# A change to a kernel

A Trainium2 kernel in raw Bass. Each change is traced through the code before it is run; then its result is given, and at the end why.

## The inputs

From the reference program:

~~~python
kernel_name = 'mk_adaln_attn_ffn_d2_seqx_r8_2f8465'
~~~

The reference program's inputs, by name, type and shape:

~~~text
x: float32 [16, 128, 128]
itok_B_0_7: int32 [16]
fside_Bx2_0: float32 [16, 2]
condB_angle: float32 [16]
condB_zX: float32 [16]
condB_zY: float32 [16]
condB_zR: float32 [16]
itok_B_0_2: int32 [16]
L0_cond_weight: float32 [8, 128, 128]
L0_cond_bias: float32 [8, 128]
L0_attn_W_key: float32 [16, 128, 64]
L0_attn_W_query: float32 [16, 128, 64]
L0_attn_W_values: float32 [16, 128, 64]
L0_attn_W_output: float32 [16, 64, 128]
L0_attn_Bias_key: float32 [16, 64]
L0_attn_Bias_query: float32 [16, 64]
L0_attn_Bias_values: float32 [16, 64]
L0_attn_Bias_output: float32 [128]
L0_ffn_Wqkv: float32 [6, 128, 3072]
L0_ffn_q_scale: float32 [6, 64]
L0_ffn_k_scale: float32 [6, 64]
L0_ffn_Wo: float32 [6, 1024, 128]
L0_ffn_ln_g: float32 [6, 128]
L0_ffn_ln_b: float32 [6, 128]
L0_ffn_W1: float32 [6, 128, 682]
L0_ffn_b1: float32 [6, 682]
L0_ffn_W2: float32 [6, 341, 128]
L0_ffn_b2: float32 [6, 128]
L1_attn_Wq: float32 [128, 128]
L1_attn_Wk: float32 [128, 128]
L1_attn_Wv: float32 [128, 256]
L1_attn_Wg: float32 [128, 256]
L1_attn_Wgk1: float32 [128, 16]
L1_attn_Wgk2: float32 [16, 128]
L1_attn_bgk2: float32 [128]
L1_attn_Wo: float32 [256, 128]
L1_attn_rms_w: float32 [64]
L1_cond2_expert_wi: float32 [4, 128, 512]
L1_cond2_expert_wo: float32 [4, 512, 128]
L1_cond2_share_wi: float32 [3, 128, 512]
L1_cond2_share_wo: float32 [3, 512, 128]
L1_cond2_gate_vecs: float32 [3, 4]
L1_cond2_gate_w1: float32 [512, 128]
L1_cond2_gate_w2: float32 [128, 4]
L1_ffn_Wg: float32 [128, 8]
L1_ffn_bg: float32 [8]
L1_ffn_W1: float32 [8, 128, 128]
L1_ffn_b1: float32 [8, 128]
L1_ffn_W2: float32 [8, 128, 128]
L1_ffn_b2: float32 [8, 128]
~~~

## The kernel

This version passes the check below. Parts that the changes do not touch are left out, as marked.

~~~python
from contextlib import ExitStack
import numpy as np
import concourse.bass as bass
from concourse import mybir
F32 = mybir.dt.float32
BF16 = mybir.dt.bfloat16
I32 = mybir.dt.int32
ALU = mybir.AluOpType
ACT = mybir.ActivationFunctionType
AX = mybir.AxisListType
B = 16
P = 128
N = B * P
HALF = P // 2
CH = 4
CW = CH * P
NCH = B // CH
HEADS, HD = 16, 64
GROUPS = 4
GH = HEADS // GROUPS
GV = GH * HD
TICKS = B * GROUPS
DEPTH = 6
LOCAL = DEPTH * TICKS
WINDOW = 32
INNER = int(P * 4 * 2 / 3)
FCH = [(0, P), (P, P), (2 * P, INNER - 2 * P)]
# ... lines 28 to 33 left out
SIDE, WIN = 16, 32
# ... lines 35 to 37 left out
RG_GROUPS = 2 * TILES
# ... lines 39 to 51 left out
TYPES, F, FJ, NEXP = 3, 512, 4, 7
PAIRS, JOBS, MJOBS = B // 2, 5 * B, NCH * 8
ME = 8
M_FIRST = 62
GLA_AHEAD, GLA_LENGTH = 4, 25
# ... lines 57 to 69 stand in the diff
SPANS = ((0, 0, BAND), (WINDOW, BAND, BAND + WINDOW), (BAND, BAND + WINDOW, P))
BLOCKS = ((0, 0), (0, WINDOW), (WINDOW, 2 * WINDOW), (2 * WINDOW, 3 * WINDOW))
R_CB, R_LNG, R_LNB, R_B2, R_MB1, R_GK, R_BO = 0, 8, 14, 20, 26, 34, 35
R_B1 = 36
R_QK = R_B1 + 6 * DEPTH
R_BV = R_QK + 4 * GROUPS
ROWS = R_BV + HEADS * HD // P
RG_PHASE = 4 + len(TWO_PI)
RG_CONST = 2 + TILES + SIDE + B + 1 + 3 * SIDE
class Semaphores:
    def __init__(self, sem):
# ... lines 81 to 97 left out
        self.xs_ready = sem("xs_ready")
# ... lines 99 to 124 left out
        self.rg_consts = sem("rg_consts")
# ... lines 126 to 197 left out
class AttentionSemaphores:
    def __init__(self, sem):
        self.qk_ready = sem("attn_qk_ready")
        self.v_ready = sem("attn_v_ready")
# ... lines 202 to 205 left out
        self.normed = sem("attn_normed")
# ... lines 207 to 210 left out
        self.qkT_moved = sem("attn_qkT_moved")
        self.sc_ready = sem("attn_sc_ready")
        self.kept = sem("attn_kept")
        self.negmax_ready = sem("attn_negmax_ready")
        self.exp_ready = sem("attn_exp_ready")
        self.rec_ready = sem("attn_rec_ready")
        self.pT_ready = sem("attn_pT_ready")
        self.pT_moved = sem("attn_pT_moved")
        self.v_moved = sem("attn_v_moved")
        self.v_spread = [sem(f"attn_v_spread{i}") for i in range(2)]
        self.o_ready = sem("attn_o_ready")
        self.p_scaled = sem("attn_p_scaled")
        self.oT_moved = sem("attn_oT_moved")
        self.y_ready = sem("attn_y_ready")
# ... lines 225 to 227 left out
def build(nc, d, out):
    with ExitStack() as ctx:
        def sb(name, shape, dt=F32):
            return ctx.enter_context(nc.sbuf_tensor(name, shape, dt))
        def sem(name):
            return ctx.enter_context(nc.semaphore(name))
        bank = [ctx.enter_context(nc.psum_tensor(f"bank{i}", [P, 512], F32)) for i in range(6)]
        scores = ctx.enter_context(nc.psum_tensor("scores", [P, 2, 512], F32))
        qk_ps = bank[0:2]
        sc_ps = scores[:, :, 0:2 * P]
        cond_ps, y_ps = bank[2][:, 0:P], bank[2][:, P:2 * P]
        pT_ps = bank[3]
        v_ps = bank[4][:, 0:GV]
# ... lines 241 to 247 stand in the diff
        ident16 = sb("ident16", [P, P], BF16)
        local_mask = sb("local_mask", [P, BAND], BF16)
        causal_mask = sb("causal_mask", [P, P], BF16)
        fill = sb("fill", [P, 2 * P])
        ropec = sb("ropec", [P, 2, HD])
        ropes = sb("ropes", [P, 2, HD])
# ... lines 254 to 259 left out
        wqk = sb("wqk", [P, GROUPS, 2, GV])
        wv = sb("wv", [P, HEADS * HD])
        wo = sb("wo", [P, HEADS * HD // P, P])
# ... lines 263 to 266 left out
        subject = sb("subject", [1, B], I32)
        l0_biases = sb("l0_biases", [P, GROUPS * 2 * GV])
# ... lines 269 to 275 stand in the diff
        rs = [sb(f"rs{i}", [P, 8]) for i in range(2)]
        qn_pair = sb("qn_pair", [P, 2, 512])
# ... lines 278 to 282 left out
        qr_pair = sb("qr_pair", [P, 2, 512])
        qr = [qr_pair[:, i, :] for i in range(2)]
# ... lines 285 to 290 stand in the diff
        rec = [sb(f"rec{i}", [P, GH]) for i in range(2)]
        pT = [sb(f"pT{i}", [P, 512]) for i in range(2)]
        on = [sb(f"on{i}", [P, GV]) for i in range(2)]
        oT = [sb(f"oT{i}", [P, HEADS * HD]) for i in range(2)]
# ... lines 295 to 299 left out
        step = sb("step", [P, 3, B])
        shift = sb("shift", [P, B, 2])
# ... lines 302 to 307 left out
        rg_flat = [p[:, :, :, :, :].rearrange("p h j t u -> p (h j t u)") for p in rg_prod_sb]
        ys = [rg_flat[0][:, 7 * CW + i * P:7 * CW + (i + 1) * P] for i in range(2)]
        rg_u = [rg_flat[0][:, i * 2 * CW:(i + 1) * 2 * CW].rearrange("p (i n) -> p i n", i=2) for i in range(2)]
        rg_hx = [t[:, :, :].rearrange("p i n -> p (i n)") for t in (qn_pair, t1_pair)]
        rg_hy = [t[:, :, :].rearrange("p i n -> p (i n)") for t in (t2_pair, qr_pair)]
        rg_slope = [q[:, :].rearrange("p (i n) -> p i n", i=2) for q in sq + pT]
        rg_zero = rg_flat[1][:, 0:RG_SIZE // P // 5]
        rg_images = nc.dram_tensor("rg_images", (RG_SIZE,), F32, kind="Internal").ap()
        xf = [sb(f"xf{i}", [P, CW]) for i in range(2)]
        xc, xq, xn = [rg_flat[0][:, 4 * CW + i * CW:5 * CW + i * CW] for i in range(3)]
# ... lines 318 to 324 stand in the diff
        diffuse = sb("diffuse", [P, 3, B])
        lap = sb("lap", [P, P])
# ... lines 327 to 331 left out
        restart = sb("restart", [P, CW])
# ... lines 333 to 344 left out
        e_spare = rg_win[:, :, :, :].rearrange("p b g w -> p (b g w)")
# ... lines 346 to 364 left out
        e_h = [rg_flat[0][:, (4 + i) * CW:(5 + i) * CW] for i in range(2)]
        e_out = [rg_flat[1][:, i * 8 * P:(i + 1) * 8 * P] for i in range(2)]
        m_w1, m_w2 = wv, wo[:, :, :].rearrange("p c e -> p (c e)")
# ... lines 368 to 373 stand in the diff
        m_g, m_h = t2, qn
        def up_of(e):
            return e_up_w[:, e * F:(e + 1) * F] if e < 4 else share_up[:, (e - 4) * F:(e - 3) * F]
        def down_of(e):
            return e_down_w[:, e * F:(e + 1) * F].rearrange("p (j e) -> p j e", j=FJ) if e < 4 \
# ... lines 379 to 384 left out
        def over(ap, shape, axis):
            return ap.unsqueeze(axis).to_broadcast(shape)
        def live(t):
            return 0 <= t < LOCAL
        @block.sync
        def _(sp):
            sp.dma_start(xin, d["x"].rearrange("b t f -> t b f")).then_inc(s.x_loaded, 16)
            sp.dma_start(ident[:, :], d["c_ident"]).then_inc(s.const_loaded, 16)
# ... lines 393 to 436 left out
            def load_attention(src_qkv):
# ... lines 438 to 440 left out
                sp.dma_start(wv[:, :], src_qkv[:, 2 * HEADS * HD:3 * HEADS * HD]).then_inc(s.wqkv_loaded, 16)
# ... lines 442 to 462 left out
            sp.wait_ge(a.v_ready, TICKS)
            load_attention(d["L0_ffn_Wqkv"][0])
            sp.wait_ge(a.y_ready, B)
# ... lines 466 to 485 left out
            sp.dma_start(m_gate[:, :], d["L1_ffn_Wg"]).then_inc(s.m_loaded, 16)
            sp.dma_start(m_gate_b[:, :], d["L1_ffn_bg"].partition_broadcast(P)).then_inc(s.m_loaded, 16)
# ... lines 488 to 504 stand in the diff
                l, g = (t + 1) // TICKS + 1, (t + 1) % TICKS - TICKS + GROUPS
                if g >= 0 and l < DEPTH:
                    sp.wait_ge(a.v_ready, TICKS + t + 2)
                    sp.wait_ge(s.wqkv_loaded, 16 * 12 + 128 * (l - 1) + 64 + 16 * g)
# ... lines 509 to 517 stand in the diff
                l = t // TICKS
                if l and l < DEPTH and t % TICKS == LOAD_UP:
# ... lines 520 to 522 left out
                if l and l < DEPTH and t % TICKS == LOAD_DOWN:
                    sp.wait_ge(s.lf_y, l * NCH)
                    load_down(d["L0_ffn_W2"][l])
            sp.wait_ge(a.y_ready, B + LOCAL)
# ... lines 527 to 530 left out
            for c in range(NCH):
                sp.wait_ge(s.out_ready, c + 1)
                sp.dma_start(out[CH * c:CH * (c + 1)].rearrange("b t f -> t b f"),
                             ZT[:, c * CW:(c + 1) * CW].rearrange("p (b f) -> p b f", b=CH)).then_inc(s.out_stored, 16)
# ... lines 535 to 543 left out
        def pe_causal(pe):
# ... lines 545 to 552 left out
            def queries(t):
# ... lines 554 to 556 left out
                if t >= 2:
                    pe.wait_ge(a.qkT_moved, t - 1)
# ... lines 559 to 561 left out
                mm.then_inc(a.qk_ready, 1)
            def turn_probs(t):
                pe.wait_ge(a.p_scaled, t + 1)
                if t:
                    pe.wait_ge(a.pT_moved, t)
# ... lines 567 to 569 left out
            def values(t):
# ... lines 571 to 574 left out
            def score(t):
                pe.wait_ge(a.qkT_moved, t + 1)
                if t:
                    pe.wait_ge(a.kept, t)
                st = qkT[t % 2]
                for r in range(2):
                    pe.matmul(sc_ps[:, r, :].rearrange("p (a k) -> p a k", a=2), ident16[:, :],
                              over(causal_mask[:, :], [P, 2, P], 1), start=True, stop=False, skip_group_check=True)
                for pair in range(2):
                    for r in range(2):
                        mm = pe.matmul(sc_ps[:, r, pair * P:(pair + 1) * P],
                                       st[r * HD:(r + 1) * HD, pair * P:(pair + 1) * P],
                                       st[r * HD:(r + 1) * HD, (2 + pair) * P:(3 + pair) * P],
                                       start=False, stop=True, skip_group_check=True)
                mm.then_inc(a.sc_ready, 1)
            def attend(t):
                pe.wait_ge(a.pT_moved, t + 1)
                pe.wait_ge(a.v_moved, t + 1)
                if t:
                    pe.wait_ge(a.oT_moved, t)
                for h in range(GH):
                    at, row, col = (h % 2 * 2 + h // 2) * P, h % 2 * HD, h // 2 * P
                    mm = pe.matmul(oT_ps[row:row + HD, col:col + P], vt[t % GROUPS][:, h * HD:(h + 1) * HD],
                                   pT[t % 2][:, at:at + P], start=True, stop=True)
                mm.then_inc(a.o_ready, 1)
            def project(b):
                pe.wait_ge(a.oT_moved, GROUPS * (b + 1))
                pe.wait_ge(s.ys_ready, min(b + 3, B))
                for c in range(8):
                    mm = pe.matmul(y_ps, wo[:, c, :], oT[b % 2][:, c * P:(c + 1) * P], start=(c == 0), stop=(c == 7))
                mm.then_inc(a.y_ready, 1)
# ... lines 606 to 632 left out
        def dve_causal(dve):
            def move_queries(t):
# ... lines 635 to 638 left out
                bias = cols[:, R_QK:R_QK + 4 * GROUPS].rearrange("p (i g c) -> p i g c", i=2, g=GROUPS)[:, :, g, :]
# ... lines 640 to 642 left out
            def inverse(t):
                dve.wait_ge(a.exp_ready, t + 1)
                if t >= 2:
                    dve.wait_ge(a.p_scaled, t - 1)
                dve.reciprocal(rec[t % 2][:, :], sums[t % 2][:, :]).then_inc(a.rec_ready, 1)
            def maximum(t):
                dve.wait_ge(a.sc_ready, t + 1)
                if t >= 2:
                    dve.wait_ge(a.exp_ready, t - 1)
                filled = t1[t % 2][:, :]
                dve.scalar_tensor_tensor(filled.rearrange("p (r n) -> p r n", r=2), sc_ps, HD ** -0.5,
                                         over(fill[:, :], [P, 2, 2 * P], 1), ALU.mult, ALU.max).then_inc(a.kept, 1)
                dve.wait_ge(a.kept, t + 1)
                dve.tensor_reduce(negmax[t % 2][:, :].rearrange("p (r a) -> p r a", r=2),
                                  filled.rearrange("p (r a k) -> p r a k", r=2, a=2), AX.X, ALU.max,
                                  negate=True).then_inc(a.negmax_ready, 1)
            def add(b):
                dve.wait_ge(a.y_ready, b + 1)
                at = slice(b * P, (b + 1) * P)
                dve.scalar_tensor_tensor(XT[:, at], y_ps, cols[:, R_BO:R_BO + 1], XT[:, at], ALU.add, ALU.add)\
                    .then_inc(a.added, 1)
# ... lines 664 to 679 left out
        def act_causal(act):
# ... lines 681 to 691 left out
            def probs(t):
# ... lines 693 to 696 left out
                for h in range(GH):
                    ex = act.activation(pr[t % 2][:, h * P:(h + 1) * P], t1[t % 2][:, h * P:(h + 1) * P], ACT.Exp,
                                        bias=negmax[t % 2][:, h:h + 1], scale=1.0,
# ... lines 700 to 784 left out
        def pe_images(pe):
            def cut(k):
# ... lines 787 to 790 left out
                for u in range(2):
# ... lines 792 to 794 left out
                    for half in range(2):
                        g = 2 * (2 * step + u) + half
                        at = (2 * u + half) * SIDE * SIDE
# ... lines 798 to 803 left out
            def place(k):
# ... lines 805 to 809 left out
                for j in range(part * SIDE // RG_STEPS, (part + 1) * SIDE // RG_STEPS):
                    for half in range(2):
                        for two in range(2):
                            rows_ = slice(two * HALF, (two + 1) * HALF)
                            to = (2 * half + two) * WIN
# ... lines 815 to 825 left out
        def dve_images(dve):
            def hats(k):
# ... lines 828 to 832 left out
                for m in range(3):
                    col = b * RG_GROUPS + 4 * step + m
# ... lines 835 to 860 left out
        def act_images(act):
            def hats(k):
# ... lines 863 to 867 left out
                for m in range(4):
                    col = b * RG_GROUPS + 4 * step + m
# ... lines 870 to 876 left out
                act.activation(rg_hy[k % 2][:, 3 * SIDE * SIDE:], rg_slope[b % SLOPES][:, 1, :], ACT.Abs,
                               bias=rg_from[:, 1, col:col + 1]).then_inc(s.rg_yabs_last, 1)
# ... lines 879 to 887 left out
        def pool_slopes(pool, b):
# ... lines 889 to 892 left out
            if b == 2:
                pool.wait_ge(a.o_ready, TICKS)
# ... lines 895 to 935 left out
        def ffn_step(u):
            c, step = divmod(u - FFN_FIRST, FFN_EVERY)
            return (c, step) if 0 <= c < DEPTH * NCH else (None, None)
# ... lines 939 to 950 stand in the diff
            step_no = [0 if part == 0 else 4 + TYPES]
            def ordered(ins):
# ... lines 953 to 956 left out
            if part == 0:
                dve.wait_ge(s.e_loaded, 16 * 9)
                ordered(dve.tensor_reduce(typem[:, :], tw, AX.X, ALU.max))
                ordered(dve.tensor_tensor(tw, tw, over(typem[:, :], [P, TYPES, 4], 2), ALU.subtract))
# ... lines 961 to 969 left out
            ordered(dve.tensor_tensor(tw, tw, over(typem[:, :], [P, TYPES, 4], 2), ALU.mult))
            by_type = pick[:, :].rearrange("p (b t) -> p b t", b=B)
            for i in range(2):
                ordered(dve.tensor_tensor(by_type, is_type[:, :, :], over(typew[:, i:i + 11:5], [P, B, TYPES], 1),
                                          ALU.mult))
                dve.tensor_reduce(type_scale[:, :, i], by_type, AX.X, ALU.add).then_inc(s.e_typed, 1)
                dve.wait_ge(s.e_typed, i + 1)
        def pe_local(pe):
            def turn_probs(t, u):
                pe.wait_ge(a.p_scaled, TICKS + t + 1)
# ... lines 980 to 986 stand in the diff
                if g == 0:
                    pe.wait_ge(s.xs_ready, 2 * b + 2)
                if l:
# ... lines 990 to 996 stand in the diff
                pe.wait_ge(a.qkT_moved, TICKS + t)
                for c in range(4):
                    mm = pe.transpose(turn_ps[:, c * P:(c + 1) * P], qr[t % 2][:, c * P:(c + 1) * P], ident[:, :])
                mm.then_inc(a.qkT_ready, 1)
            def project(t):
                l, b, g = t // TICKS, t // GROUPS, t % GROUPS
                pe.wait_ge(a.oT_moved, TICKS + t + 1)
                pe.wait_ge(s.wo_loaded, 32 + (64 * (l - 1) + 16 * (g + 1) if l else 0))
                if g == 0:
                    pe.wait_ge(a.added, B + b)
                for c in range(2):
# ... lines 1008 to 1054 stand in the diff
                if step == F_MEAN:
                    pe.wait_ge(s.lf_shifted, 2 * (c + 1))
                    if c:
# ... lines 1058 to 1098 left out
            pe.wait_ge(s.wqkv_loaded, 16 * 12)
            def slot(u):
                if live(u - L_QKV):
# ... lines 1102 to 1113 stand in the diff
                c = ffn_last(u)
                if c is not None:
# ... lines 1116 to 1126 stand in the diff
            return slot
        def dve_local(dve):
            def tables(l):
# ... lines 1130 to 1138 left out
            def ffn(c, step):
# ... lines 1140 to 1161 left out
                if 0 <= j < 3:
                    w, col = FCH[j][1], R_B1 + DEPTH * (3 + j) + l
# ... lines 1164 to 1169 left out
                if 0 <= j < 3:
                    w, col = FCH[j][1], R_B1 + DEPTH * j + l
# ... lines 1172 to 1177 left out
            def state(c):
                l, at = c // NCH, slice(c % NCH * CW, (c % NCH + 1) * CW)
# ... lines 1180 to 1182 left out
            def add(t):
                if live(t) and t % GROUPS == GROUPS - 1:
                    b = t // GROUPS
                    dve.wait_ge(a.y_ready, B + t + 1)
                    at = slice(b % B * P, (b % B + 1) * P)
                    dve.tensor_tensor(ZT[:, at], yl_ps, ZT[:, at], ALU.add).then_inc(a.added, 1)
# ... lines 1189 to 1197 left out
            def cosines(t):
                if live(t):
# ... lines 1200 to 1202 left out
                    dve.wait_ge(a.normed, t + 1)
                    if t >= 2:
                        dve.wait_ge(a.qr_ready, t - 1)
                    dve.tensor_tensor(t1[t % 2][:, :].rearrange("p (i h e) -> p i h e", i=2, h=GH),
                                      qn[t % 2][:, :].rearrange("p (i h e) -> p i h e", i=2, h=GH),
                                      over(tabc[l % 2][:, :, :], [P, 2, GH, HD], 2), ALU.mult).then_inc(a.roped_c, 1)
            def inverse(t):
                if live(t):
                    dve.wait_ge(a.exp_ready, TICKS + t + 1)
                    dve.wait_ge(a.p_scaled, TICKS + t - 1)
                    dve.reciprocal(rec[t % 2][:, :], sums[t % 2][:, :]).then_inc(a.rec_ready, 1)
            def normed(t):
                if live(t):
                    dve.wait_ge(a.rs_ready, t + 1)
                    if t >= 2:
                        dve.wait_ge(a.roped_c, t - 1)
                        dve.wait_ge(a.roped_s, t - 1)
                    dve.tensor_tensor(heads(qn[t % 2][:, :]), heads(qk_ps[t % 2][:, :]),
                                      over(rs[t % 2][:, :], [P, 8, HD], 2), ALU.mult).then_inc(a.normed, 1)
            def summed(t):
                if live(t):
                    dve.wait_ge(a.squared, t + 1)
                    if t >= 2:
                        dve.wait_ge(a.clamped, t - 1)
                    dve.tensor_reduce(ss[t % 2][:, :, 0], heads(sq[t % 2][:, :]), AX.X, ALU.add).then_inc(a.summed, 1)
                    if t >= 2:
# ... lines 1229 to 1257 stand in the diff
                if c is not None:
                    ffn(c, step)
                c = ffn_last(u - 1)
                if c is not None:
# ... lines 1262 to 1293 stand in the diff
        def act_local(act):
            def shift(to, of, edge):
                act.copy(to[0:HALF, :], of[0:HALF, :]).then_inc(edge, 1)
                lag = lambda ap: ap.rearrange("p (b t) -> p b t", t=P)
                act.copy(lag(to[HALF:P, :])[:, :, 1:P], lag(of[HALF:P, :])[:, :, 0:P - 1]).then_inc(edge, 1)
            def ffn(c, step):
                if step == F_SHIFT:
# ... lines 1301 to 1303 left out
                    shift(xf[c % 2], ZT[:, c % NCH * CW:(c % NCH + 1) * CW], s.lf_shifted)
# ... lines 1305 to 1309 left out
                if step == F_GELU:
                    for j in range(3):
                        w = FCH[j][1]
# ... lines 1313 to 1358 stand in the diff
                if live(u) and u % GROUPS == 0:
# ... lines 1360 to 1385 stand in the diff
                    l = t // TICKS
                    if t % TICKS == 0:
                        pool.wait_ge(s.tables_ready, 3 * l + 3)
                    pool.wait_ge(a.normed, t + 1)
                    if t >= 2:
                        pool.wait_ge(a.qr_ready, t - 1)
                    pool.tensor_tensor(t2[t % 2][:, :].rearrange("p (i h f e) -> p i h f e", i=2, h=GH, f=2),
                                       qn[t % 2][:, :].rearrange("p (i h f e) -> p i h f e", i=2, h=GH, f=2)
                                       [:, :, :, ::-1, :],
                                       over(tabs[l % 2][:, :, :].rearrange("p i (f e) -> p i f e", f=2),
                                            [P, 2, GH, 2, HD // 2], 2), ALU.mult).then_inc(a.roped_s, 1)
                t = u - L_QKV
                if live(t):
                    pool.wait_ge(a.clamped, t + 1)
                    if t >= 2:
                        pool.wait_ge(a.normed, t - 1)
                    pool.tensor_tensor(rs[t % 2][:, :], ssc[t % 2][:, :], neg_half[:, 0:8], ALU.pow)\
                        .then_inc(a.rs_ready, 1)
                c, step = ffn_step(u - 1)
                if step == F_VAR:
                    pool.wait_ge(s.lf_vareps, c + 1)
                    if c:
                        pool.wait_ge(s.lf_spread, c)
                    pool.tensor_tensor(xr[:, :], xv[:, :], neg_half[:, 0:CH], ALU.pow).then_inc(s.lf_rstd, 1)
# ... lines 1410 to 1428 left out
        def gla_pe(pe, c, step):
            at = slice(c * CW, (c + 1) * CW)
            if step == 0:
# ... lines 1432 to 1434 left out
                pe.matmul(bank[4][:, :], lap[:, :], XT[:, at], start=True, stop=True).then_inc(s.g_lapx, 1)
# ... lines 1436 to 1485 left out
            if step in (19, 23):
                pair = (step - 19) // 4
# ... lines 1488 to 1506 left out
        def gla_dve(dve, c, step):
            at, seqs = slice(c * CW, (c + 1) * CW), slice(c * CH, (c + 1) * CH)
# ... lines 1509 to 1589 left out
            if step in (20, 24):
                pair = (step - 20) // 4
# ... lines 1592 to 1976 left out
        def moe_act(act):
            def leave(c):
                act.wait_ge(s.out_turned, c + 1)
                act.copy(ZT[:, chunk(c)], bank[4][:, :]).then_inc(s.out_ready, 1)
            for k in range(MJOBS):
# ... lines 1982 to 1985 left out
                act.activation(m_g[k % 2][:, :], bank[k % 2][:, :], ACT.Gelu,
                               bias=cols[:, R_MB1 + e:R_MB1 + e + 1]).then_inc(s.m_gelu, 1)
# ... lines 1988 to 1991 left out
        def _(pe):
# ... lines 1993 to 2005 left out
            pe.transpose(pT_ps[:, 0:ROWS], rows[:, :], ident[0:ROWS, 0:ROWS]).then_inc(s.cond_turned, 1)
            pe.wait_ge(s.cond_state, 4)
            pe.wait_ge(s.rg_consts, 9)
# ... lines 2009 to 2012 left out
            pe.wait_ge(s.rg_consts, 1)
            pe_images(pe)
            pe.wait_ge(s.rg_moved, B)
            pe.wait_ge(s.rg_consts, 10)
# ... lines 2017 to 2020 left out
        def _(dve):
            dve.memset(rows[:, :], 0.0).then_inc(s.rows_zeroed, 1)
            dve.memset(ones[:, :], 1.0).then_inc(s.rg_consts, 1)
# ... lines 2024 to 2029 stand in the diff
            rigid_phase(dve)
            dve.wait_ge(s.const_loaded, 16 * 7)
            dve.tensor_copy(ident16[:, :], ident[:, :]).then_inc(s.rg_consts, 1)
            dve.tensor_copy(local_mask[:, :], mask_wide).then_inc(s.rg_consts, 1)
            dve.tensor_copy(causal_mask[:, :], causal_wide).then_inc(s.rg_consts, 1)
            dve.wait_ge(s.consts_set, 7)
            dve.tensor_copy(m_pick[0:ME, :], pick_wide).then_inc(s.rg_consts, 1)
            for c in range(NCH):
                dve.wait_ge(s.x_turned, c + 1)
                dve.tensor_copy(XT[:, c * CW:(c + 1) * CW], qk_ps[c % 2][:, :]).then_inc(s.x_state, 1)
# ... lines 2040 to 2056 left out
        def _(act):
# ... lines 2058 to 2069 left out
        def _(pool):
# ... lines 2071 to 2082 left out
def constants():
# ... lines 2084 to 2091 left out
    lag = tok[:, None] - tok[None, :]
# ... lines 2093 to 2098 left out
    quad, row = tok // WIN, tok % WIN
# ... lines 2100 to 2135 left out
~~~

## The check

Each version is built for the chip and then run in the instruction-level simulator with its race detector on. The run must end, and the outputs must be finite and agree with the reference within bounds. A version can fail by a data race, a semaphore race, a deadlock, NaN or inf, wrong values, a read of memory that it has not written, or a refusal by the build. The simulator fills memory that was never written with NaN and refuses most reads of bytes that still belong to an earlier tile.

## Change 1, to the kernel above

~~~diff
--- before.py
+++ after.py
@@ -57,13 +57,13 @@
 C_SCORE, C_V, C_EXP, C_TURN, C_ATTEND, C_OUT, C_ADD = 1, 2, 2, 3, 4, 5, 6
 C_BIAS, C_SUBJECT = 3, 2
 C_SLOTS = TICKS + C_ADD
-L_QKV, L_ROPE, L_COS, L_SUM, L_TURN, L_SCORE, L_V, L_MOVE, L_EXP, L_PROB, L_PROJ = 1, 2, 3, 4, 5, 6, 5, 6, 7, 8, 9
+L_QKV, L_ROPE, L_COS, L_SUM, L_TURN, L_V, L_MOVE, L_EXP, L_REC, L_PROB, L_PROJ = 1, 2, 3, 4, 5, 7, 8, 8, 9, 10, 11
+L_SCORE, L_ATTEND, L_OUT = 7, 11, 12
 FFN_FIRST, FFN_EVERY = TICKS // NCH + L_PROJ, TICKS // NCH
 F_SHIFT, F_MEAN, F_SQUARE, F_VAR, F_SPREAD, F_GATE, F_GELU, F_UP, F_DOWN = 0, 1, 2, 3, 6, 7, 10, 11, 14
 TAIL, SLOTS = LOCAL + L_PROJ, LOCAL + L_PROJ + FFN_EVERY + 2
 TYPED = FFN_FIRST + F_GELU + 1 + 4 * FFN_EVERY
 LOAD_UP, LOAD_DOWN = 17, 20
-LATER = {0: (1, 2), 1: (2, 1), 8: (10, 0), 9: (10, 1)}
 SLOT_V = ((0, 1), (0, 0), (1, 1))
 BAND = 2 * WINDOW
 GB = GH * BAND
@@ -241,7 +241,8 @@
         oT_ps = bank[5][:, 0:GV]
         turn_ps, ffn_ps = bank[2], bank[3]
         vl_ps, pTl_ps, yl_ps = bank[4][:, 0:GV], bank[4][:, GV:GV + GB], bank[5][:, 0:P]
-        sl_ps, ol_ps = scores[:, :, 0:P], scores[:, :, P:2 * P]
+        sl_ps = scores[:, :, 0:2 * P].rearrange("p r (i k) -> p r i k", i=2)
+        ol_ps = scores[:, :, 2 * P:4 * P].rearrange("p c (i n) -> p c i n", i=2)
         XT = sb("XT", [P, N])
         ZT = sb("ZT", [P, N])
         ident = sb("ident", [P, P])
@@ -269,7 +270,7 @@
         qkscale = sb("qkscale", [P, DEPTH, 2, HD])
         tabc = [sb(f"tabc{i}", [P, 2, HD]) for i in range(2)]
         tabs = [sb(f"tabs{i}", [P, 2, HD]) for i in range(2)]
-        xs = [sb(f"xs{i}", [P, P]) for i in range(2)]
+        xs = [sb(f"xs{i}", [P, P]) for i in range(3)]
         sq = [sb(f"sq{i}", [P, 512]) for i in range(2)]
         ss = [sb(f"ss{i}", [P, 8, 2]) for i in range(2)]
         ssc = [sb(f"ssc{i}", [P, 8]) for i in range(2)]
@@ -285,6 +286,7 @@
         qkT = [sb(f"qkT{i}", [P, 512]) for i in range(2)]
         vt = [sb(f"vt{i}", [P, GV]) for i in range(GROUPS)]
         negmax = [sb(f"negmax{i}", [P, GH]) for i in range(2)]
+        negmax_pair = sb("negmax_pair", [P, 2 * GH])
         rowmax = [sb(f"rowmax{i}", [P, GH]) for i in range(2)]
         pr = [sb(f"pr{i}", [P, 512]) for i in range(2)]
         sums = [sb(f"sums{i}", [P, GH]) for i in range(2)]
@@ -318,7 +320,7 @@
         xv, xr = sb("xv", [P, CH]), sb("xr", [P, CH])
         gl = [rg_flat[1][:, j * CW:(j + 1) * CW] for j in range(3)]
         hg = [rg_flat[1][:, (3 + j) * CW:(4 + j) * CW] for j in range(3)]
-        vx = [rg_flat[1][:, 6 * CW + i * GV:6 * CW + (i + 1) * GV] for i in range(2)]
+        vx = [rg_flat[1][:, 6 * CW + i * GV:6 * CW + (i + 1) * GV] for i in range(4)]
         xin = ZT[:, :].rearrange("p (b f) -> p b f", b=B)
         cond_in = oT[0][:, :].rearrange("p (s h) -> p s h", s=SUBJ)
         mask_wide, causal_wide, pick_wide = t1[0][:, 0:BAND], t1[1][:, 0:P], oT[1][0:ME, 0:ME * P]
@@ -368,6 +370,8 @@
         m_pick = sb("m_pick", [P, ME * P], BF16)
         m_b2 = sb("m_b2", [P, P])
         m_hotT = qkT[0]
+        qkT_local = qkT + [e_spare[:, 13 * F:14 * F]]
+        pr_local = [pr[i % 2][:, i // 2 * GB:(i // 2 + 1) * GB] for i in range(4)]
         m_hot16 = [sb("m_hot16", [P, CW], BF16)[:, :], e_spare[:, 12 * F:12 * F + CW // 2].bitcast(BF16)]
         m_gate, m_gate_b, m_rank = sb("m_gate", [P, ME]), sb("m_gate_b", [P, ME]), sb("m_rank", [P, ME])
         m_logits, m_hot, m_max = sb("m_logits", [P, CH * ME]), sb("m_hot", [P, CH * ME]), sb("m_max", [P, CH])
@@ -488,17 +492,18 @@
             sp.dma_start(m_rank[:, :], d["c_rank"]).then_inc(s.m_loaded, 16)
             for t in range(LOCAL + 32):
                 if live(t):
-                    near, far = vt[t % 3], vx[t % 2]
+                    near, far = vt[t % 4], vx[t % 4]
                     sp.wait_ge(a.v_moved, TICKS + t + 1)
-                    sp.wait_ge(a.o_ready, TICKS + t - 1)
+                    if t >= 4:
+                        sp.wait_ge(a.o_ready, TICKS + t - 3)
                     if t >= 2:
                         sp.wait_ge(a.v_spread[t % 2], 64 * (t // 2))
                     for to, half, key, a_pair in ((0, 0, WINDOW, 0), (0, 1, HD, 0), (HD, 0, WINDOW, 1), (HD, 1, 0, 1)):
                         sp.dma_start(far[to:to + HD, half * P:(half + 1) * P],
                                      near[key:key + BAND, a_pair * P:(a_pair + 1) * P]).then_inc(a.v_spread[t % 2], 16)
-                l, g = (t + 4) // TICKS + 1, (t + 4) % TICKS - TICKS + GROUPS
+                l, g = (t + 6) // TICKS + 1, (t + 6) % TICKS - TICKS + GROUPS
                 if g >= 0 and l < DEPTH:
-                    sp.wait_ge(a.qk_ready, TICKS + t + 5)
+                    sp.wait_ge(a.qk_ready, TICKS + t + 7)
                     sp.wait_ge(s.wqkv_loaded, 16 * 12 + 128 * (l - 1) + 16 * g)
                     sp.dma_start(wqk[:, g, :, :], d["L0_ffn_Wqkv"][l][:, 0:2 * HEADS * HD]
                                  .rearrange("e (i g n) -> e g i n", i=2, g=GROUPS)[:, g, :, :]).then_inc(s.wqkv_loaded, 16)
@@ -509,9 +514,9 @@
                     sp.dma_start(wv[:, g * GV:(g + 1) * GV],
                                  d["L0_ffn_Wqkv"][l][:, 2 * HEADS * HD + g * GV:2 * HEADS * HD + (g + 1) * GV])\
                         .then_inc(s.wqkv_loaded, 16)
-                l, g = (t - 4) // TICKS + 1, (t - 4) % TICKS - TICKS + GROUPS
-                if t >= 4 and g >= 0 and l < DEPTH:
-                    sp.wait_ge(a.y_ready, B + t - 3)
+                l, g = (t - 5) // TICKS + 1, (t - 5) % TICKS - TICKS + GROUPS
+                if t >= 5 and g >= 0 and l < DEPTH:
+                    sp.wait_ge(a.y_ready, B + t - 4)
                     sp.wait_ge(s.wo_loaded, 32 + 64 * (l - 1) + 16 * g)
                     sp.dma_start(wo[:, 2 * g:2 * g + 2, :], d["L0_ffn_Wo"][l][g * GV:(g + 1) * GV, :]
                                  .rearrange("(c p) e -> p c e", p=P)).then_inc(s.wo_loaded, 16)
@@ -939,12 +944,10 @@
         def ffn_last(u):
             c, step = divmod(u - FFN_FIRST - F_DOWN - 2, FFN_EVERY)
             return c if step == 0 and 0 <= c < DEPTH * NCH else None
-        def projections(u, place):
-            for t in range(max(u - L_PROJ - 2, 0), u - L_PROJ + 1):
-                step = (t + L_PROJ - FFN_FIRST) % FFN_EVERY if t + L_PROJ >= FFN_FIRST else 2
-                to, where = LATER.get(step, (step, 2))
-                if live(t) and (t + L_PROJ + to - step, where) == (u, place):
-                    yield t
+        def pair_at(u, lag):
+            return (u - lag, u - lag + 1) if (u - lag) % 2 == 0 and live(u - lag) else None
+        def through(t):
+            return TICKS + min(max(t, 0), LOCAL)
         def bursts(u):
             return ffn_step(u)[1] == F_GELU
         def types_dve(dve, part):
@@ -980,7 +983,7 @@
                 pe.wait_ge(a.pT_moved, TICKS + t)
                 pe.wait_ge(a.v_moved, TICKS + min(u - 1 - L_V, LOCAL - 1) + 1)
                 for r in range(2):
-                    mm = pe.transpose(pTl_ps[:, r * P:(r + 1) * P], pr[t % 2][:, r * P:(r + 1) * P], ident[:, :])
+                    mm = pe.transpose(pTl_ps[:, r * P:(r + 1) * P], pr_local[t % 4][:, r * P:(r + 1) * P], ident[:, :])
                 mm.then_inc(a.pT_ready, 1)
             def queries(t):
                 l, b, g = t // TICKS, t // GROUPS, t % GROUPS
@@ -990,7 +993,7 @@
                     pe.wait_ge(s.wqkv_loaded, 16 * 12 + 128 * (l - 1) + 16 * (g + 1))
                 if t >= 2:
                     pe.wait_ge(a.normed, t - 1)
-                pe.matmul(qk_ps[t % 2][:, :], xs[b % 2][:, :], wqk[:, g, :, :].rearrange("p i n -> p (i n)"),
+                pe.matmul(qk_ps[t % 2][:, :], xs[b % 3][:, :], wqk[:, g, :, :].rearrange("p i n -> p (i n)"),
                           start=True, stop=True).then_inc(a.qk_ready, 1)
             def turn_queries(t):
                 pe.wait_ge(a.qr_ready, t + 1)
@@ -1008,47 +1011,52 @@
                     mm = pe.matmul(yl_ps, wo[:, 2 * g + c, :], oT[b % 2][:, (2 * g + c) * P:(2 * g + c + 1) * P],
                                    start=(g == 0 and c == 0), stop=(g == GROUPS - 1 and c == 1))
                 mm.then_inc(a.y_ready, 1)
-            def score(t, u):
-                pe.wait_ge(a.qkT_moved, TICKS + t + 1)
-                pe.wait_ge(a.exp_ready, TICKS + t)
-                if live(u - 1 - L_PROB):
-                    pe.wait_ge(a.oT_moved, TICKS + u - L_PROB)
-                st = qkT[t % 2]
+            def score(pair_, u):
+                pe.wait_ge(a.qkT_moved, TICKS + pair_[1] + 1)
                 for r in range(2):
-                    pe.matmul(sl_ps[:, r, :].rearrange("p (a k) -> p a k", a=2), ident16[:, :],
-                              over(local_mask[:, :], [P, 2, BAND], 1), start=True, stop=False, skip_group_check=True)
-                for pair in range(2):
-                    for key, lo in BLOCKS:
+                    pe.matmul(sl_ps[:, r, :, :].rearrange("p i (a k) -> p (i a) k", a=2), ident16[:, :],
+                              over(local_mask[:, :], [P, 4, BAND], 1), start=True, stop=False, skip_group_check=True)
+                for t in pair_:
+                    st = qkT_local[t % 3]
+                    for pair in range(2):
+                        for key, lo in BLOCKS:
+                            for r in range(2):
+                                row = slice(r * HD, (r + 1) * HD)
+                                mm = pe.matmul(sl_ps[lo:lo + WINDOW, r, t % 2, pair * BAND:(pair + 1) * BAND],
+                                               st[row, pair * P + lo:pair * P + lo + WINDOW],
+                                               st[row, (2 + pair) * P + key:(2 + pair) * P + key + BAND],
+                                               start=False, stop=True, skip_group_check=True)
+                mm.then_inc(a.sc_ready, 2)
+            def attend(pair_):
+                pe.wait_ge(a.pT_moved, TICKS + pair_[1] + 1)
+                for t in pair_:
+                    pe.wait_ge(a.v_spread[t % 2], 64 * (t // 2 + 1))
+                    for k, (_, lo, hi) in enumerate(SPANS):
                         for r in range(2):
-                            row = slice(r * HD, (r + 1) * HD)
-                            mm = pe.matmul(sl_ps[lo:lo + WINDOW, r, pair * BAND:(pair + 1) * BAND],
-                                           st[row, pair * P + lo:pair * P + lo + WINDOW],
-                                           st[row, (2 + pair) * P + key:(2 + pair) * P + key + BAND],
-                                           start=False, stop=True, skip_group_check=True)
-                mm.then_inc(a.sc_ready, 1)
-            def attend(t, u):
-                pe.wait_ge(a.pT_moved, TICKS + t + 1)
-                pe.wait_ge(a.v_spread[t % 2], 64 * (t // 2 + 1))
-                pe.wait_ge(a.oT_moved, TICKS + t)
-                if live(u - L_EXP):
-                    pe.wait_ge(a.exp_ready, TICKS + u - L_EXP + 1)
-                for k, (_, lo, hi) in enumerate(SPANS):
-                    for r in range(2):
-                        for pair in range(2):
-                            row = slice(pair * HD, (pair + 1) * HD)
-                            at = SLOT_V[k][pair] * P + r * HD
-                            values = vt[t % 3] if k == 2 * pair else vx[t % 2]
-                            mm = pe.matmul(ol_ps[r * HD:(r + 1) * HD, pair, lo:hi], values[row, at:at + HD],
-                                           pT[t % 2][row, r * P + lo:r * P + hi],
-                                           start=True, stop=True, skip_group_check=True)
-                mm.then_inc(a.o_ready, 1)
+                            for pair in range(2):
+                                row = slice(pair * HD, (pair + 1) * HD)
+                                at = SLOT_V[k][pair] * P + r * HD
+                                values = vt[t % 4] if k == 2 * pair else vx[t % 4]
+                                mm = pe.matmul(ol_ps[r * HD:(r + 1) * HD, pair, t % 2, lo:hi], values[row, at:at + HD],
+                                               pT[t % 2][row, r * P + lo:r * P + hi],
+                                               start=True, stop=True, skip_group_check=True)
+                mm.then_inc(a.o_ready, 2)
+            def tiles(u):
+                scored, attended = pair_at(u, L_SCORE), pair_at(u, L_ATTEND)
+                if scored or attended:
+                    pe.wait_ge(a.exp_ready, through(u - L_SCORE))
+                    pe.wait_ge(a.oT_moved, through(u - L_ATTEND))
+                if scored:
+                    score(scored, u)
+                if attended:
+                    attend(attended)
             def values(t):
                 l, b, g = t // TICKS, t // GROUPS, t % GROUPS
                 pe.wait_ge(a.v_moved, TICKS + t)
                 pe.wait_ge(a.pT_moved, TICKS + max(t + L_V - L_PROB + 1, 0))
                 if l:
                     pe.wait_ge(s.wqkv_loaded, 16 * 12 + 128 * (l - 1) + 64 + 16 * (g + 1))
-                pe.matmul(vl_ps, xs[b % 2][:, :], wv[:, g * GV:(g + 1) * GV], start=True, stop=True)\
+                pe.matmul(vl_ps, xs[b % 3][:, :], wv[:, g * GV:(g + 1) * GV], start=True, stop=True)\
                     .then_inc(a.v_ready, 1)
             def ffn(c, step):
                 l = c // NCH
@@ -1102,12 +1110,8 @@
                     queries(u - L_QKV)
                 if live(u - L_PROB):
                     turn_probs(u - L_PROB, u)
-                for t in projections(u, 0):
-                    project(t)
                 if live(u - L_TURN):
                     turn_queries(u - L_TURN)
-                for t in projections(u, 1):
-                    project(t)
                 c, step = ffn_step(u)
                 if c is not None:
                     ffn(c, step)
@@ -1116,11 +1120,8 @@
                     down(c, 2)
                 if live(u - L_V):
                     values(u - L_V)
-                if live(u - L_SCORE):
-                    score(u - L_SCORE, u)
-                if live(u - L_PROB):
-                    attend(u - L_PROB, u)
-                for t in projections(u, 2):
+                tiles(u)
+                for t in pair_at(u, L_OUT) or ():
                     project(t)
             for u in range(TAIL):
                 slot(u)
@@ -1229,29 +1230,29 @@
                         dve.wait_ge(a.rs_ready, t - 1)
                     dve.wait_ge(a.summed, t + 1)
                     dve.tensor_reduce(ssc[t % 2][:, :], ss[t % 2][:, :, :], AX.X, ALU.max).then_inc(a.clamped, 1)
-            def maximum(t, u):
-                if live(t):
-                    dve.wait_ge(a.sc_ready, TICKS + t + 1)
-                    if live(u - L_PROB):
-                        dve.wait_ge(a.o_ready, TICKS + u - L_PROB + 1)
-                    dve.wait_ge(a.exp_ready, TICKS + t - 1)
-                    dve.tensor_reduce(negmax[t % 2][:, :].rearrange("p (r a) -> p r a", r=2),
-                                      sl_ps.rearrange("p r (a k) -> p r a k", a=2), AX.X, ALU.max, negate=True)\
-                        .then_inc(a.negmax_ready, 1)
+            def maximum(u):
+                scored = pair_at(u, L_SCORE)
+                if scored:
+                    dve.wait_ge(a.sc_ready, TICKS + scored[1] + 1)
+                    dve.wait_ge(a.o_ready, through(u - L_ATTEND + 2))
+                    dve.wait_ge(a.exp_ready, TICKS + scored[0])
+                    dve.tensor_reduce(negmax_pair[:, :].rearrange("p (r i a) -> p r (i a)", r=2, i=2),
+                                      sl_ps.rearrange("p r i (a k) -> p r (i a) k", a=2), AX.X, ALU.max, negate=True)\
+                        .then_inc(a.negmax_ready, 2)
             def pT_copy(t):
                 if live(t):
                     dve.wait_ge(a.pT_ready, TICKS + t + 1)
                     dve.wait_ge(a.o_ready, TICKS + t - 1)
                     dve.tensor_copy(pT[t % 2][:, 0:GB], pTl_ps).then_inc(a.pT_moved, 1)
             def slot(u):
-                t = u - L_PROJ
-                if live(t) and bursts(u - 1):
-                    b, g = t // GROUPS, t % GROUPS
-                    dve.wait_ge(a.o_ready, TICKS + t + 1)
+                attended = pair_at(u, L_OUT)
+                if attended and bursts(u - 1):
+                    b, g = attended[0] // GROUPS, attended[0] % GROUPS
+                    dve.wait_ge(a.o_ready, TICKS + attended[1] + 1)
                     if g == 0:
-                        dve.wait_ge(a.y_ready, B + max(t - GROUPS, 0))
-                    dve.tensor_copy(oT[b % 2][:, g * GV:(g + 1) * GV].rearrange("p (c n) -> p c n", c=2), ol_ps)\
-                        .then_inc(a.oT_moved, 1)
+                        dve.wait_ge(a.y_ready, B + max(attended[0] - GROUPS, 0))
+                    dve.tensor_copy(oT[b % 2][:, g * GV:(g + 2) * GV].rearrange("p (i c n) -> p i c n", i=2, c=2),
+                                    ol_ps.rearrange("p c i n -> p i c n")).then_inc(a.oT_moved, 2)
                 if bursts(u - 1):
                     pT_copy(u - L_PROB)
                 c, step = ffn_step(u - 1)
@@ -1262,32 +1263,27 @@
                     state(c)
                 if bursts(u):
                     pT_copy(u - L_PROB)
-                add(u - 1 - L_PROJ)
+                add(u - L_OUT)
                 if u in (TYPED, TYPED + FFN_EVERY):
                     types_dve(dve, u // (TYPED + 1))
                 turned(u - L_SUM)
                 cosines(u - L_COS)
-                if bursts(u - 1):
-                    normed(u - L_ROPE)
-                    inverse(u - L_EXP)
-                else:
-                    inverse(u - L_EXP)
-                    normed(u - L_ROPE)
+                inverse(u - L_REC)
+                normed(u - L_ROPE)
+                maximum(u - 1)
                 t = u - L_TURN
                 if live(t) and bursts(u):
                     dve.wait_ge(a.qkT_ready, t + 1)
-                    dve.wait_ge(a.sc_ready, TICKS + t - 1)
-                    dve.tensor_copy(qkT[t % 2][:, :], turn_ps[:, :]).then_inc(a.qkT_moved, 1)
+                    dve.wait_ge(a.sc_ready, TICKS + t - 2)
+                    dve.tensor_copy(qkT_local[t % 3][:, :], turn_ps[:, :]).then_inc(a.qkT_moved, 1)
                 t = u - L_V
                 if live(t) and bursts(u):
                     dve.wait_ge(a.v_ready, TICKS + t + 1)
-                    dve.wait_ge(a.o_ready, TICKS + t - 2)
-                    dve.wait_ge(a.v_spread[(t - 3) % 2], 64 * ((t - 3) // 2 + 1))
-                    dve.tensor_copy(vt[t % 3][:, :], vl_ps).then_inc(a.v_moved, 1)
+                    dve.wait_ge(a.o_ready, TICKS + t - 3)
+                    dve.tensor_copy(vt[t % 4][:, :], vl_ps).then_inc(a.v_moved, 1)
                 summed(u - L_QKV)
                 if u % TICKS == TICKS // 2 and u // TICKS + 1 < DEPTH:
                     tables(u // TICKS + 1)
-                maximum(u - L_SCORE, u)
             for u in range(TAIL):
                 slot(u)
             return slot
@@ -1313,46 +1309,56 @@
                         act.wait_ge(s.lf_gate, 3 * c + j + 1)
                         act.activation(gl[j][0:w, :], gl[j][0:w, :], ACT.Gelu).then_inc(s.lf_gelu, 1)
                     act.activation(unread[:, :], xs[0][:, 0:1], ACT.Exp, scale=0.0)
-            def slot(u):
-                t = u - L_MOVE
-                if live(t) and not bursts(u - 1):
-                    act.wait_ge(a.v_ready, TICKS + t + 1)
-                    act.wait_ge(a.o_ready, TICKS + t - 2)
-                    if t >= 3:
-                        act.wait_ge(a.v_spread[(t - 3) % 2], 64 * ((t - 3) // 2 + 1))
-                    act.copy(vt[t % 3][:, :], vl_ps).then_inc(a.v_moved, 1)
+            def exponentials(u):
                 t = u - L_EXP
                 if live(t):
                     act.wait_ge(a.negmax_ready, TICKS + t + 1)
-                    act.wait_ge(a.pT_ready, TICKS + t - 1)
+                    act.wait_ge(a.pT_ready, TICKS + max(t - 3, 0))
                     act.wait_ge(a.rec_ready, TICKS + t - 1)
                     if bursts(u - 1):
-                        act.wait_ge(a.oT_moved, TICKS + u - L_PROJ + 1)
+                        act.wait_ge(a.oT_moved, through(u - L_ATTEND + 1))
                     for h in range(GH):
-                        ex = act.activation(pr[t % 2][:, h * BAND:(h + 1) * BAND],
-                                            sl_ps[:, h // 2, h % 2 * BAND:(h % 2 + 1) * BAND],
-                                            ACT.Exp, bias=negmax[t % 2][:, h:h + 1],
+                        col = h // 2 * GH + t % 2 * 2 + h % 2
+                        ex = act.activation(pr_local[t % 4][:, h * BAND:(h + 1) * BAND],
+                                            sl_ps[:, h // 2, t % 2, h % 2 * BAND:(h % 2 + 1) * BAND],
+                                            ACT.Exp, bias=negmax_pair[:, col:col + 1],
                                             scale=1.0, accum_out=sums[t % 2][:, h:h + 1])
                     ex.then_inc(a.exp_ready, 1)
+            def pT_copy(u):
                 t = u - L_PROB
                 if live(t) and not bursts(u) and not bursts(u - 1):
                     act.wait_ge(a.pT_ready, TICKS + t + 1)
                     act.wait_ge(a.o_ready, TICKS + t - 1)
                     act.copy(pT[t % 2][:, 0:GB], pTl_ps).then_inc(a.pT_moved, 1)
-                t = u - L_PROJ
-                if live(t) and not bursts(u - 1):
-                    b, g = t // GROUPS, t % GROUPS
-                    act.wait_ge(a.o_ready, TICKS + t + 1)
-                    if g == 0:
-                        act.wait_ge(a.y_ready, B + max(t - GROUPS, 0))
-                    act.copy(oT[b % 2][:, g * GV:(g + 1) * GV].rearrange("p (c n) -> p c n", c=2), ol_ps)\
-                        .then_inc(a.oT_moved, 1)
+            def squares(u):
                 t = u - L_QKV
                 if live(t):
                     act.wait_ge(a.qk_ready, TICKS + t + 1)
                     if t >= 2:
                         act.wait_ge(a.summed, t - 1)
                     act.activation(sq[t % 2][:, :], qk_ps[t % 2][:, :], ACT.Square).then_inc(a.squared, 1)
+            def slot(u):
+                t = u - L_MOVE
+                if live(t) and not bursts(u - 1):
+                    act.wait_ge(a.v_ready, TICKS + t + 1)
+                    act.wait_ge(a.o_ready, TICKS + max(t - 3, 0))
+                    act.copy(vt[t % 4][:, :], vl_ps).then_inc(a.v_moved, 1)
+                attended = pair_at(u, L_OUT)
+                if attended and not bursts(u - 1):
+                    b, g = attended[0] // GROUPS, attended[0] % GROUPS
+                    act.wait_ge(a.o_ready, TICKS + attended[1] + 1)
+                    if g == 0:
+                        act.wait_ge(a.y_ready, B + max(attended[0] - GROUPS, 0))
+                    act.copy(oT[b % 2][:, g * GV:(g + 2) * GV].rearrange("p (i c n) -> p i c n", i=2, c=2),
+                             ol_ps.rearrange("p c i n -> p i c n")).then_inc(a.oT_moved, 2)
+                if (u - L_EXP) % 2 == 0:
+                    pT_copy(u)
+                    squares(u)
+                    exponentials(u)
+                else:
+                    exponentials(u)
+                    pT_copy(u)
+                    squares(u)
                 if u == TYPED + 2:
                     act.wait_ge(s.e_arg, 1)
                     act.activation(typew[:, :], typew[:, :], ACT.Exp).then_inc(s.e_exp, 1)
@@ -1360,26 +1366,26 @@
                     b = u // GROUPS
                     if b >= B:
                         act.wait_ge(s.lf_state, (b - B) // CH + 1)
-                    if b >= 2:
-                        act.wait_ge(a.v_ready, TICKS + u - GROUPS)
-                    shift(xs[b % 2], ZT[:, b % B * P:(b % B + 1) * P], s.xs_ready)
+                    if b >= 3:
+                        act.wait_ge(a.v_ready, TICKS + u - 2 * GROUPS)
+                    shift(xs[b % 3], ZT[:, b % B * P:(b % B + 1) * P], s.xs_ready)
                 c, step = ffn_step(u)
                 if c is not None:
                     ffn(c, step)
                 t = u - L_TURN
                 if live(t) and not bursts(u):
                     act.wait_ge(a.qkT_ready, t + 1)
-                    act.wait_ge(a.sc_ready, TICKS + t - 1)
-                    act.copy(qkT[t % 2][:, :], turn_ps[:, :]).then_inc(a.qkT_moved, 1)
+                    act.wait_ge(a.sc_ready, TICKS + max(t - 2, 0))
+                    act.copy(qkT_local[t % 3][:, :], turn_ps[:, :]).then_inc(a.qkT_moved, 1)
             for u in range(TAIL):
                 slot(u)
             return slot
         def pool_local(pool):
             def slot(u):
-                t = u - L_EXP
+                t = u - L_REC
                 if live(t):
                     pool.wait_ge(a.rec_ready, TICKS + t + 1)
-                    p = pr[t % 2][:, 0:GB].rearrange("p (h k) -> p h k", h=GH)
+                    p = pr_local[t % 4].rearrange("p (h k) -> p h k", h=GH)
                     pool.tensor_tensor(p, p, over(rec[t % 2][:, :], [P, GH, BAND], 2), ALU.mult).then_inc(a.p_scaled, 1)
                 t = u - L_ROPE
                 if live(t):
@@ -2024,6 +2030,7 @@
             dve.memset(mean_w[:, :], 1.0 / P).then_inc(s.rg_consts, 1)
             dve.memset(xs[0][HALF:P, 0:1], 0.0).then_inc(s.rg_consts, 1)
             dve.memset(xs[1][HALF:P, 0:1], 0.0).then_inc(s.rg_consts, 1)
+            dve.memset(xs[2][HALF:P, 0:1], 0.0).then_inc(s.rg_consts, 1)
             for i in range(2):
                 dve.memset(xf[i][HALF:P, :].rearrange("p (b t) -> p b t", b=CH)[:, :, 0:1], 0.0)\
                     .then_inc(s.rg_consts, 1)
~~~

### Trace

1. Hunks, in order.
 - Lags become L_TURN 5, L_V 7, L_MOVE 8, L_EXP 8, L_REC 9, L_PROB 10, L_PROJ 11, L_SCORE 7, L_ATTEND 11, L_OUT 12. `LATER` goes.
 - `sl_ps` and `ol_ps` hold two tiles each in the two `scores` banks.
 - `xs` has 3 buffers, `negmax_pair` is new, `vx` has 4, `qkT_local` has 3, `pr_local` has 4 halves, `vt` is used mod 4.
 - SP load points move. `pair_at` and `through` replace `projections`.
 - PE score/attend work on pairs and add 2 to `sc_ready`/`o_ready`. DVE maximum and the oT copies are paired.
 - ACT order depends on parity. The Pool scale moves to L_REC. One `rg_consts` memset is added.

2. Parity. `pair_at(u, 7)` and `pair_at(u, 11)` need odd u; `pair_at(u, 12)` needs even u. FFN_FIRST = 16+11 = 27, so `bursts` holds at 37+16c, always odd. The DVE oT copy under `bursts(u - 1)` thus falls on even slots. `through(u - L_ATTEND + 1)` at u=38 asks for TICKS+28; the copy of pair (26,27) gives exactly that. An odd slot there would have hung; none occurs.

3. Does PE wait on ACT while ACT waits on PE? In odd slot U, `tiles` waits `exp_ready` TICKS+U-7, i.e. tile U-8, which ACT does in slot U. In that slot the oT copy is absent and `exponentials` follows only the v move, whose values came in PE slot U-1. Its maximum is in DVE slot U-1 (`maximum(u - 1)`, scored in U-2). `oT_moved` TICKS+U-11 comes from ACT slot U-1, or after a burst from DVE slot U-1. No cycle. In even slots ACT runs the pT copy and squares before exponentials, and the maximum needs only PE slot u-1.

4. First trips. U=7 scores (0,1) after `qkT_moved` TICKS+2. DVE slot 8 gives `negmax_ready` TICKS+2; ACT slots 8 and 9 take tiles 0 and 1. U=9 waits `exp_ready` TICKS+2. `rec` of tile 0 is at slot 9, its transpose at 10, attend (0,1) at 11, oT copy and project at 12.

5. Middle trip, U=37. ACT does exp 29 before its GELU; DVE does `pT_copy(27)`, then `qkT` tile 32 and `vt` tile 30 after `values(30)`, which needs `v_moved` of tile 29 and `pT_moved` of tile 27. In slot 38 DVE waits `o_ready` TICKS+28 from PE 37. It closes.

6. Last trip. Pair (382,383) is scored at 389, attended at 393, moved and projected at 394 = TAIL-1. `add(383)` falls on 395, inside SLOTS = 413; FFN chunk 23 ends at 411 and its `state` at 412. `through` clamps at LOCAL, so no wait asks for too much.

7. Buffer reuse. `vt[t % 4]` waits `o_ready` TICKS+t-3, so attend t-4 is done; that attend waited `v_spread`, so the SP reads of `near` are done too, which covers the removed v_spread wait. `vx[t % 4]` has the same count. `qkT_local[t % 3]` waits `sc_ready` t-2, tile t-3. `pr_local[t % 4]` waits `pT_ready` t-3, tile t-4. `pT[t % 2]` waits `o_ready` t-1, tile t-2. `negmax_pair` waits `exp_ready` TICKS+scored[0], all earlier exps. `xs[b % 3]` waits `v_ready` TICKS+u-8, through tile u-9, the last of b-3. oT for b waits `y_ready` 4b-4, all of b-2.

8. Layouts. `negmax_pair` column is r*4+i*2+a; ACT uses `h // 2 * GH + t % 2 * 2 + h % 2`, the same. The mask matmul writes 4×64 = 256 columns of one bank; scores then accumulate with start=False before any attend. Attend's start=True clears bits, not data, as the Trainium skill's PSUM page states, so finished scores survive. The oT copy maps (i, c, n) onto `g*GV:(g+2)*GV` with n = 128, as project reads it. `pr_local` slices end at 512 = width.

9. Bank sharing. PE writes the `scores` banks only after the exps and the oT move; DVE maximum waits `o_ready` through(u'-9), covering attend of the same slot. ACT's oT copy and DVE maximum may read these banks together. The PSUM page warns that even reads collide. The earlier code leaves its ACT oT copy and DVE maximum behind the same `o_ready` count with no mutual wait, and it passed, so this check evidently tolerates two readers. Burst slots order ACT exp after the DVE copy.

10. SP loads. wqk g is replaced at t=54+g after `qk_ready` TICKS+t+7 = tile 60+g; next needed at slot 65+g, while SP waits on slot 62+g. wv is at t=59+g, after all wqk counts. wo is at t=65+g after tile 60+g is projected; first needed at slot 76. LOAD_DOWN at 64l+20 waits for chunk 4l-1, finished around slot 64l+27; the next spread tile is attended at 64l+31. No loop.

11. `rg_consts`. Old order: ones 1, mean_w 2, xs 3-4, xf 5-6, ident16 7, local_mask 8, causal_mask 9, m_pick 10. Now causal_mask is 10 and m_pick 11, while PE still waits 9 and 10. Does PE read causal_mask too early? Causal `score(0)` first waits `a.qkT_moved`, which the causal `move_queries` in `dve_causal` appears to raise (its body is left out), later on the same queue than the mask copy. VectorE is strict FIFO, and the TRN2 page for that engine says a next op that is held starts only after the pipe drains, so an increment by a later op covers the copy. The code uses this cross-engine inference already: `exp_ready` rides only on the last of four activations. m_pick is read in the MoE phase, after many later DVE increments. Closed, subject to the hidden increment.

12. Several-engine semaphores. `oT_moved`, `pT_moved`, `v_moved` and `qkT_moved` alternate ACT/DVE, but each next producer waits on PE work that itself waited for the previous count, so increments stay ordered.

13. New memory. `xs[2]` column 0 in the upper half is memset, the rest is written by `shift`. `e_spare[13F:14F]` starts beyond m_hot16's end at 12F+256; its size and other users are left out, as is the total for the 544 added bytes. `vx` ends at column 4096 of `rg_flat[1]`, whose size is also unseen. An increment of 2 is built by `then_inc(..., 2)`; the skill's overview says compute semaphores go by 1, without naming a refusal.

14. Weighing. No printed line yields a certain fault. The riskiest access is causal_mask behind the unshifted wait of 9, held by the `qkT_moved` wait; next is the unseen `e_spare` range. The forecast is a pass.

Verdict before the run: it passes the check (chance of passing: 77 in 100).

### Result

The version failed with a data race.

~~~text
PsumBankConflict: PSUM bank conflict (core 0): DVE READ(scores) and the earlier Activation READ(scores) both use PSUM bank 6, partitions 0-31, and nothing orders them: the earlier instruction is Activation instruction #916 and engine DVE is only synchronized with Activation instructions through #913.
Prior Instruction I-44538 : ACT TensorCopy out=[dt.float32@oT0_set:[[1024, 128], [1, 512]]] in=[dt.float32@scores_set+256:[[1024, 128], [128, 2], [512, 2], [1, 128]]]  update:S[attn_oT_moved]+=2
Current Instruction I-32187 : DVE TensorReduce out=[dt.float32@negmax_pair_set:[[8, 128], [1, 8]]] in=[dt.float32@scores_set:[[1024, 128], [512, 2], [64, 4], [1, 64]]] op=AluOpType.max axis=AxisListType.X negate=True  update:S[attn_negmax_ready]+=2
~~~

## Trying a fix

Step 9 found this pair and wrongly took two readers of one bank for tolerated. I-44538 is the ACT oT copy, which adds 2 to `attn_oT_moved`; I-32187 is the DVE maximum on bank 6. The repair must make the paired `maximum` wait for that copy.

~~~diff
--- before.py
+++ after.py
@@ -1235,5 +1235,5 @@
                 if scored:
                     dve.wait_ge(a.sc_ready, TICKS + scored[1] + 1)
-                    dve.wait_ge(a.o_ready, through(u - L_ATTEND + 2))
+                    dve.wait_ge(a.oT_moved, through(u - L_ATTEND + 2))
                     dve.wait_ge(a.exp_ready, TICKS + scored[0])
                     dve.tensor_reduce(negmax_pair[:, :].rearrange("p (r i a) -> p r (i a)", r=2, i=2),
~~~

For the pair scored at slot 11, DVE now waits for `oT_moved` TICKS+2, which ACT raises early in slot 12 and which itself follows `o_ready` TICKS+2. After a burst DVE makes that copy earlier in its own slot 38, so nothing blocks. The following increment needs an attend that waits for exponentials behind this maximum, so the count is ordered. The remaining risk is a later fault in left-out lines, chiefly the `e_spare` range or a hidden count. Chance of passing: 77 in 100.

The patched version passed the check.

The run confirms that the added order cures this conflict and that nothing else in the check fails; the patched version was not run on a chip. The repair need not be this one: any wait that orders the two reads would do, and the copy could instead wait for the maximum, which no run tried. The pairing stays. Given up is the overlap of DVE's maximum with ACT's oT copy. The wait on `a.oT_moved` before the exponentials in slots after a burst looks redundant now, since they wait for `negmax_ready` behind the same copy.

## Why change 1 failed

`sl_ps` and `ol_ps` are different columns of the same two banks, and by the Trainium skill's PSUM page the rule goes by bank and 32-partition quadrant, reads against reads included. Before the change, each ACT copy followed an exponential that waited for the maximum, and `score` waited for the earlier copies. On a chip the page measured ScalarE-read against VectorE-read raising `PSUM_COLLISION`, mostly with wrong data.

The trace in hindsight. Step 9 went wrong. It found the pair, then closed it with "The earlier code leaves its ACT oT copy and DVE maximum behind the same `o_ready` count with no mutual wait, and it passed".

There was a mutual order. The old ACT slot ran the exponentials before the oT copy, and they waited `a.negmax_ready, TICKS + t + 1`. With L_EXP 7 and L_SCORE 6, slot u+1's exponential of tile u-6 needs slot u's maximum, so the copy of tile u-8 followed that maximum. In the other direction the old `score` waited `oT_moved` TICKS+u-L_PROB. The change puts the copy ahead of `exponentials`. Reading the removed ACT block in order would have shown it, and the page's own warning on reads was set aside. Step 14's "No printed line yields a certain fault" falls with it, since both reads and their waits are printed.

Step 11 leans on the pipe drain, which the VectorE page calls no data-visibility fence, so the drain alone is weak support for it. Its conclusion was not refuted: the patched version leaves those waits as they are, and it passes.

To carry over. When a change moves a PSUM read ahead of another instruction on its engine, list the waits that instruction carried, and check every access by another engine to the same bank and quadrant, read against read included.
